# A change to a kernel

A Trainium2 kernel in Tile for eight cores. Each change is traced through the code before it is run; then its result is given, and at the end why.

## The inputs

From the reference program:

~~~python
kernel_name = 'mk_cond_seq_d2_seqx_r4_c5be8f'
~~~

The reference program's inputs, by name, type and shape, before any split over the cores:

~~~text
x: bfloat16 [64, 64, 256]
cond_256: bfloat16 [64, 64]
L0_cond_norm_w: bfloat16 [256, 64]
L0_cond_up_w: bfloat16 [2048, 256]
L0_cond_down_w: bfloat16 [256, 1024]
L1_cond_Wd: bfloat16 [128, 256]
L1_cond_bd: bfloat16 [128]
L1_cond_Wu: bfloat16 [256, 128]
L1_cond_bu: bfloat16 [256]
L1_cond_Wdd: bfloat16 [32768, 64]
L1_cond_bdd: bfloat16 [32768]
L1_cond_Wdu: bfloat16 [32768, 64]
L1_cond_bdu: bfloat16 [32768]
~~~

## The kernel

This version passes the check below. Lines that stand in the diff are not repeated here, as marked.

~~~python
import concourse.bass as bass
import concourse.tile as tile
from concourse import mybir
from concourse.masks import make_identity
AF = mybir.ActivationFunctionType
ALU = mybir.AluOpType
AX = mybir.AxisListType
BF = mybir.dt.bfloat16
F16 = mybir.dt.float16
F32 = mybir.dt.float32
ALL = ("core_a", "core_b", "hbm")
GROUPS = [list(range(8))]
# ... lines 13 to 19 stand in the diff
        "L1_cond_Wdd": (ALL, None),
        "L1_cond_bdd": (ALL,),
        "L1_cond_Wdu": (ALL, None),
        "L1_cond_bdu": (ALL,),
    }
def kernel(tc: tile.TileContext, ins: dict, outs: list) -> None:
    nc = tc.nc
    x = ins["x"]
    cond = ins["cond_256"]
    norm_w = ins["L0_cond_norm_w"]
    up_w = ins["L0_cond_up_w"]
    down_w = ins["L0_cond_down_w"]
    Wd, bd = ins["L1_cond_Wd"], ins["L1_cond_bd"]
    Wu, bu = ins["L1_cond_Wu"], ins["L1_cond_bu"]
    Wdd, bdd = ins["L1_cond_Wdd"], ins["L1_cond_bdd"]
    Wdu, bdu = ins["L1_cond_Wdu"], ins["L1_cond_bdu"]
    out = outs[0]
    E = mybir.EngineType
    with (
        tc.sbuf_pool(name="const", bufs=1) as cp,
        tc.sbuf_pool(name="work", bufs=2) as wp,
# ... lines 41 to 61 stand in the diff
        wu_n = cp.tile([32, 128], BF, name="wu_n")
        bdu_n = cp.tile([32, 128], BF, name="bdu_n")
        bd_sb = cp.tile([128, 1], BF, name="bd_sb")
        bu_sb = cp.tile([128, 256], BF, name="bu_sb")
# ... lines 66 to 98 stand in the diff
                cc.wait_inc(cc.sems[i], 16, acquire=[dst[:]])
# ... lines 100 to 139 stand in the diff
                    for t in range(2):
# ... lines 141 to 266 stand in the diff
                x1v = x1s[t][:].rearrange("q (p t) -> q t p", t=2)
# ... lines 268 to 274 stand in the diff
                    bb = t * 2 + b
                    for dt in range(2):
                        nc.tensor.matmul(
# ... lines 278 to 302 stand in the diff
            sw = cp.tile([128, 1], F32, name="sw")
            nc.vector.reciprocal(out=sw[:], in_=mw[:])
            tq = cp.tile([128, 256], BF, name="tq")
            nc.vector.tensor_scalar(out=tq[:], in0=dnT[:], scalar1=sw[:], scalar2=192.0, op0=ALU.mult, op1=ALU.add)
# ... lines 307 to 362 stand in the diff
~~~

## The check

Each version is built for the chip and then run in the instruction-level simulator with its race detector on. The run must end, and the outputs must be finite and agree with the reference within bounds. A version can fail by a data race, a semaphore race, a deadlock, NaN or inf, wrong values, a read of memory that it has not written, or a refusal by the build. The simulator fills memory that was never written with NaN and refuses most reads of bytes that still belong to an earlier tile. Tile gives a tile its slot at its first write; tiles of one tag take their slots in the order in which the code first writes them, while other ready work may be reordered; a deadlock over slots is found when the kernel is built. The race detector takes semaphore waits and drains, with what follows from them, as order. Queue order serves between TensorE's matmuls and transposes, except in the row-tile case below; on another engine it does not order a compute instruction's write after an earlier compute instruction's read, whatever the distance. It also counts as data races, when nothing orders them, two engines on one PSUM bank and 32-partition quadrant, reads included; two matmuls from different row tiles of one tiling mode into one bank and quadrant; and two Pool instructions in which different Q7 cores both read or both write the same 16 partitions, the cores being counted from each operand's start partition. A wait on an engine's compute instruction covers its earlier compute instructions. Most reads of SBUF or PSUM bytes last written under another tensor's name are refused, padding included.

## Change 1, to the kernel above

~~~diff
--- before.py
+++ after.py
@@ -13,7 +13,6 @@
 def input_shard_spec():
     return {
         "x": (ALL, None, None),
-        "L0_cond_up_w": (ALL, None),
         "L0_cond_down_w": (None, ALL),
         "L1_cond_Wd": (ALL, None),
         "L1_cond_Wu": (ALL, None),
@@ -41,21 +40,21 @@
         tc.psum_pool(name="ps", bufs=2) as pp,
         tc.manual_schedule(engines={E.PE, E.Activation, E.DVE, E.Pool, E.SP}),
     ):
-        upS = [cp.tile([128, 129], F32, name="upS0"), cp.tile([128, 128], F32, name="upS1")]
-        upT = [cp.tile([128, 8, 129], F32, name="upT0"), cp.tile([128, 8, 128], F32, name="upT1")]
+        asum = cp.tile([128, 1], F32, name="asum")
+        asums = cp.tile([128, 8, 1], F32, name="asums")
         dnS = cp.tile([128, 256], BF, name="dnS")
         wdT = cp.tile([128, 8, 256], BF, name="wdT")
         gsrc = [cp.tile([128, 8, 256], BF, name=f"gsrc{w}") for w in range(2)]
         grecv = [cp.tile([128, 8, 256], BF, name=f"grecv{w}") for w in range(2)]
         fin = [cp.tile([128, 256], BF, name=f"fin{t}") for t in range(4)]
         every = [cp.tile([128, 8, 256], BF, name=f"every{t}") for t in range(4)]
-        up_sb = cp.tile([128, 2, 256], BF, name="up_sb")
+        up_sb = [[cp.tile([128, 4, 256], BF, name=f"up_sb{hf}{g}") for g in range(2)] for hf in range(2)]
+        upT = [[cp.tile([128, 2, 512], BF, name=f"upT{hf}{g}") for g in range(2)] for hf in range(2)]
         dn_sb = cp.tile([128, 2, 128], BF, name="dn_sb")
         cond2 = cp.tile([64, 2, 64], BF, name="cond2")
         wdd = cp.tile([128, 32, 64], BF, name="wdd")
         x_sb = cp.tile([128, 4, 256], BF, name="x_sb")
         nw = cp.tile([128, 2, 64], BF, name="nw")
-        cown = cp.tile([8, 2, 64], BF, name="cown")
         wdu = cp.tile([128, 32, 64], BF, name="wdu")
         wd_n = cp.tile([16, 256], BF, name="wd_n")
         bdd_n = cp.tile([16, 256], BF, name="bdd_n")
@@ -66,33 +65,35 @@
         idb = cp.tile([128, 128], BF, name="idb")
         idf = cp.tile([128, 128], F32, name="idf")
         idh = cp.tile([128, 128], F16, name="idh")
-        BD = cp.tile([128, 2, 64], BF, name="BD")
-        BDo = cp.tile([128, 2, 8], BF, name="BDo")
+        cTs = cp.tile([128, 64], BF, name="cTs")
+        cTu = cp.tile([128, 64], BF, name="cTu")
         ones = cp.tile([128, 128], F32, name="ones")
         mhalf = cp.tile([128, 4], F32, name="mhalf")
         warm = cp.tile([128, 8], F32, name="warm")
         wz = cp.tile([128, 512], BF, name="wz")
-        dTp = [cp.tile([128, 2, 128], BF, name=f"dTp{i}") for i in range(2)]
         nc.vector.memset(warm[:], 0.0)
         nc.vector.memset(wz[:], 0.0)
-        nc.scalar.activation(out=warm[:], in_=warm[:], func=AF.Gelu)
-        nc.sync.dma_start(out=up_sb[:], in_=up_w[:, :].rearrange("(j p) d -> p j d", p=128))
-        nc.scalar.dma_start(out=dn_sb[:], in_=down_w[:, :].rearrange("(t p) f -> p t f", p=128))
-        nc.sync.dma_start(out=wdd[:], in_=Wdd[:, :].rearrange("(p j) h -> p j h", j=32))
+        nc.vector.memset(ones[:], 1.0)
+        def up_load(hf, g):
+            r0 = (1024 if g == 0 else 0) + hf * 512
+            nc.sync.dma_start(out=up_sb[hf][g][:], in_=up_w[r0:r0 + 512, :].rearrange("(j p) d -> p j d", p=128))
+        up_load(0, 0)
         nc.scalar.dma_start(out=cond2[:], in_=cond[:, :].rearrange("b (o h) -> b o h", o=1).broadcast_to([64, 2, 64]))
         nc.sync.dma_start(out=x_sb[:], in_=x[:, :, :].rearrange("b s d -> (b s) d").rearrange("(t p) d -> p t d", p=128))
         nc.scalar.dma_start(out=nw[:], in_=norm_w[:, :].rearrange("(t p) h -> p t h", p=128))
-        pid = nc.scalar.partition_id()
-        nc.scalar.dma_start(out=cown[:], in_=cond[bass.ds(pid * 8, 8), :].rearrange("b (o h) -> b o h", o=1).broadcast_to([8, 2, 64]))
-        for tl in (BD, BDo):
-            nc.vector.memset(tl[:], 0.0)
-        nc.vector.memset(ones[:], 1.0)
+        nc.scalar.activation(out=warm[:], in_=warm[:], func=AF.Gelu)
+        up_load(0, 1)
+        nc.sync.dma_start(out=dn_sb[:], in_=down_w[:, :].rearrange("(t p) f -> p t f", p=128))
+        up_load(1, 0)
+        up_load(1, 1)
+        nc.sync.dma_start(out=wdd[:], in_=Wdd[:, :].rearrange("(p j) h -> p j h", j=32))
+        pid = nc.vector.partition_id()
         wps = pp.tile([128, 512], F32, name="wps", tag="gp")
-        for i in range(6):
+        for i in range(5):
             nc.tensor.matmul(wps[:], lhsT=wz[:, 0:128], rhs=wz[:], start=True, stop=True)
         with tc.collective(
-            replica_groups=GROUPS, sems=9,
-            shared_outs=[upT[0][:], upT[1][:], wdT[:], grecv[0][:], grecv[1][:]] + [e[:] for e in every],
+            replica_groups=GROUPS, sems=8,
+            shared_outs=[asums[:], wdT[:], grecv[0][:], grecv[1][:]] + [e[:] for e in every],
         ) as cc:
             def gather(i, dst, src):
                 cc.remote_dma_broadcast_einops(dst[:], src[:], remote_sem=cc.sems[i], repeat="R p f -> S p R f")
@@ -100,40 +101,46 @@
             make_identity(nc, idb[:])
             nc.gpsimd.dma_start(out=bdd_n[:], in_=bdd[:].rearrange("(n d) -> n d", d=256))
             nc.gpsimd.dma_start(out=wd_n[:], in_=Wd[:, :])
-            nc.gpsimd.memset(mhalf[:], -0.5)
-            nc.vector.tensor_copy(out=idf[:], in_=idb[:])
-            nc.vector.tensor_copy(out=idh[:], in_=idb[:])
-            junk2 = cp.tile([128, 256], BF, name="junk2")
-            asum = cp.tile([128, 1], F32, name="asum")
-            nc.scalar.activation(out=junk2[:], in_=dn_sb[:].rearrange("p t f -> p (t f)"), func=AF.Abs, accum_out=asum[:])
-            nc.scalar.copy(out=upS[0][:, 128:129], in_=asum[:])
-            for j in range(2):
-                tpu = pp.tile([128, 2, 128], BF, name="tpu", tag="tr")
-                for dt in range(2):
-                    nc.tensor.transpose(tpu[:, dt, :], up_sb[:, j, dt * 128:(dt + 1) * 128], idb[:])
-                nc.vector.tensor_copy(out=upS[j][:, 0:128].bitcast(BF), in_=tpu[:].rearrange("p t f -> p (t f)"))
-                gather(j, upT[j], upS[j])
-            nc.vector.memset(wdu[:, 0, 0:2], 0.0)
-            for q in range(2):
-                nc.sync.dma_start(out=wdu[:, q * 16:(q + 1) * 16, :], in_=Wdu[q * 2048:(q + 1) * 2048, :].rearrange("(d p) h -> p d h", p=128))
             nc.gpsimd.dma_start(out=bdu_n[:], in_=bdu[:].rearrange("(d n) -> d n", n=128))
             nc.gpsimd.dma_start(out=wu_n[:], in_=Wu[:, :])
-            for i in range(2):
-                nc.gpsimd.memset(dTp[i][:], 0.0)
-            ctp = pp.tile([128, 64], BF, name="ctp", tag="mm")
-            nc.tensor.transpose(ctp[:], cond2[:].rearrange("b j h -> b (j h)"), idb[:64, :64])
-            nc.vector.tensor_scalar(out=BD[0:64, 0, :], in0=ctp[0:64, :], scalar1=0.1, scalar2=None, op0=ALU.mult)
-            nc.vector.tensor_scalar(out=BD[64:128, 1, :], in0=ctp[64:128, :], scalar1=0.1, scalar2=None, op0=ALU.mult)
-            tpd = pp.tile([128, 256], BF, name="tpd", tag="mm")
-            for dt in range(2):
-                nc.tensor.transpose(tpd[:, dt * 128:(dt + 1) * 128], dn_sb[:, dt, :], idb[:])
-            dnT = cp.tile([128, 256], BF, name="dnT")
-            nc.scalar.copy(out=dnT[:], in_=tpd[:])
+            nc.gpsimd.memset(mhalf[:], -0.5)
+            nc.vector.tensor_copy(out=idh[:], in_=idb[:])
+            nc.vector.tensor_copy(out=idf[:], in_=idb[:])
+            ups = {}
+            def up_t(hf, g):
+                tp = pp.tile([128, 2, 4, 128], BF, name="tpu", tag="tr")
+                for k in range(2):
+                    for j in range(4):
+                        nc.tensor.transpose(tp[:, k, j, :], up_sb[hf][g][:, j, k * 128:(k + 1) * 128], idb[:])
+                ups[hf, g] = tp
+            def up_c(hf, g, eng):
+                o, i_ = upT[hf][g][:], ups[hf, g][:].rearrange("p k j f -> p k (j f)")
+                if eng == "v":
+                    nc.vector.tensor_copy(out=o, in_=i_)
+                else:
+                    nc.scalar.copy(out=o, in_=i_)
+            hT = cp.tile([128, 2, 512], BF, name="hT")
+            sc = cp.tile([128, 2, 8], F32, name="sc")
+            xps = {}
+            def x_t(tt):
+                xp = pp.tile([128, 2, 4, 64], BF, name="xp", tag="vp")
+                for dt in range(2):
+                    for u in range(2):
+                        nc.tensor.transpose(xp[:, dt, 2 * u:2 * u + 2, :].rearrange("p b s -> p (b s)"), x_sb[:, tt * 2 + u, dt * 128:(dt + 1) * 128], idb[:])
+                xps[tt] = xp
+            def x_c(tt):
+                for dt in range(2):
+                    nc.vector.tensor_tensor(
+                        out=hT[:, dt, tt * 256:(tt + 1) * 256].rearrange("p (b s) -> p b s", b=4),
+                        in0=xps[tt][:, dt, :, :],
+                        in1=sc[:, dt, tt * 4:(tt + 1) * 4].rearrange("p (b o) -> p b o", o=1).broadcast_to([128, 4, 64]),
+                        op=ALU.mult)
             wT = [cp.tile([128, 2048], BF, name=f"wT{w}") for w in range(2)]
             bases = [cp.tile([128, 32], F32, name=f"base{w}") for w in range(2)]
+            base_n = cp.tile([16, 256], F32, name="base_n")
+            base_un = cp.tile([32, 128], F32, name="base_un")
             def gen_base(w):
                 if w == 0:
-                    base_n = cp.tile([16, 256], F32, name="base_n")
                     nc.vector.scalar_tensor_tensor(out=base_n[:], in0=bdd_n[:], scalar=0.1, in1=wd_n[:], op0=ALU.mult, op1=ALU.add)
                     base_nv = base_n[:].rearrange("n (p t) -> n t p", t=2)
                     bpd = pp.tile([128, 2, 16], F32, name="bpd", tag="mm")
@@ -141,126 +148,108 @@
                         nc.tensor.transpose(bpd[:, t, :], base_nv[:, t, :], idf[:16, :16])
                     nc.vector.tensor_copy(out=bases[0][:].rearrange("p (n t) -> p n t", t=2), in_=bpd[:].rearrange("p t n -> p n t"))
                 else:
-                    base_un = cp.tile([32, 128], F32, name="base_un")
                     nc.vector.scalar_tensor_tensor(out=base_un[:], in0=bdu_n[:], scalar=0.1, in1=wu_n[:], op0=ALU.mult, op1=ALU.add)
                     bpu = pp.tile([128, 32], F32, name="bpu", tag="mm")
                     nc.tensor.transpose(bpu[:], base_un[:], idf[:32, :32])
                     nc.vector.tensor_copy(out=bases[1][:], in_=bpu[:])
-            def gen_t(w, g):
+            def gen_t(w, g, eng="a"):
                 src = wdd if w == 0 else wdu
                 tp = pp.tile([128, 8, 128], BF, name="tp", tag="tr")
                 for i in range(8):
                     e = g * 8 + i
                     nc.tensor.transpose(tp[:, i, :], src[:, 2 * e:2 * e + 2, :].rearrange("p s h -> p (s h)"), idb[:])
                 if w == 0:
-                    nc.scalar.copy(out=wT[0][:].rearrange("q (p j) -> q j p", j=16)[:, g * 8:(g + 1) * 8, :], in_=tp[:])
-                else:
-                    nc.scalar.copy(out=wT[1][:, g * 1024:(g + 1) * 1024], in_=tp[:].rearrange("q i p -> q (i p)"))
-            def gen_m(w, m):
-                mp = pp.tile([128, 4, 2, 64], F32, name="mp", tag="mm")
-                for i in range(4):
-                    e = m * 4 + i
-                    nc.tensor.matmul(mp[:, i, :, :].rearrange("p s b -> p (s b)"), lhsT=wT[w][:, e * 128:(e + 1) * 128], rhs=BD[:].rearrange("p s b -> p (s b)"), start=True, stop=True)
-                k0 = m * 8
-                if w == 0:
-                    o4 = gsrc[0][:].rearrange("p s (k b) -> p k s b", b=8)[:, k0:k0 + 8]
-                else:
-                    o4 = gsrc[1][:].rearrange("p s (b k) -> p k s b", k=32)[:, k0:k0 + 8]
-                nc.vector.tensor_tensor(
-                    out=o4, in0=mp[:].rearrange("p i t (s b) -> p (i t) s b", b=8),
-                    in1=bases[w][:, k0:k0 + 8].rearrange("p (k s b) -> p k s b", s=1, b=1).broadcast_to([128, 8, 8, 8]),
-                    op=ALU.add)
+                    o, i_ = wT[0][:].rearrange("q (p j) -> q j p", j=16)[:, g * 8:(g + 1) * 8, :], tp[:]
+                else:
+                    o, i_ = wT[1][:, g * 1024:(g + 1) * 1024], tp[:].rearrange("q i p -> q (i p)")
+                if eng == "a":
+                    nc.scalar.copy(out=o, in_=i_)
+                else:
+                    nc.vector.tensor_copy(out=o, in_=i_)
+            def gen_m(w, m, engs="vv"):
+                mps = [pp.tile([128, 8, 64], F32, name="mp", tag="mm") for s in range(2)]
+                for i in range(8):
+                    e = m * 8 + i
+                    for s in range(2):
+                        nc.tensor.matmul(mps[s][:, i, :], lhsT=wT[w][s * 64:(s + 1) * 64, e * 128:(e + 1) * 128], rhs=cTs[s * 64:(s + 1) * 64, :], start=True, stop=True)
+                for s in range(2):
+                    ks = slice(m * 16 + s, (m + 1) * 16, 2)
+                    if w == 0:
+                        o4 = gsrc[0][:].rearrange("p s (k b) -> p k s b", b=8)[:, ks]
+                    else:
+                        o4 = gsrc[1][:].rearrange("p s (b k) -> p k s b", k=32)[:, ks]
+                    bs = bases[w][:, ks].rearrange("p (k s b) -> p k s b", s=1, b=1).broadcast_to([128, 8, 8, 8])
+                    if engs[s] == "v":
+                        nc.vector.tensor_tensor(out=o4, in0=mps[s][:].rearrange("p k (s b) -> p k s b", b=8), in1=bs, op=ALU.add)
+                    else:
+                        gt = wp.tile([128, 512], BF, name="gt", tag="gt")
+                        nc.scalar.copy(out=gt[:], in_=mps[s][:].rearrange("p k c -> p (k c)"))
+                        nc.gpsimd.tensor_tensor(out=o4, in0=gt[:].rearrange("p (k s b) -> p k s b", s=8, b=8), in1=bs, op=ALU.add)
             def gen_x(w):
                 cc.remote_dma_broadcast_einops(grecv[w][:], gsrc[w][:], remote_sem=cc.sems[2 + w], rearrange="R p S f -> S p R f")
                 cc.wait_inc(cc.sems[2 + w], 16, acquire=[grecv[w][:]])
-            gen_base(0)
-            gen_t(0, 0)
-            gen_t(0, 1)
-            ss = cp.tile([128, 4], F32, name="ss")
-            for t in range(4):
-                junk = wp.tile([128, 256], BF, name="junk")
-                nc.scalar.activation(out=junk[:], in_=x_sb[:, t, :], func=AF.Square, accum_out=ss[:, t:t + 1])
-            nwp = pp.tile([128, 128], BF, name="nwp", tag="mm")
-            nc.tensor.transpose(nwp[:], nw[:].rearrange("p t h -> p (t h)"), idb[:])
-            nwT = cp.tile([128, 128], BF, name="nwT")
-            nc.vector.tensor_copy(out=nwT[:], in_=nwp[:])
-            cop = pp.tile([128, 8], BF, name="cop", tag="mm")
-            nc.tensor.transpose(cop[:], cown[:].rearrange("b j h -> b (j h)"), idb[:8, :8])
-            nc.vector.tensor_copy(out=BDo[0:64, 0, :], in_=cop[0:64, :])
-            nc.vector.tensor_copy(out=BDo[64:128, 1, :], in_=cop[64:128, :])
-            scp = pp.tile([128, 2, 8], F32, name="scp", tag="mm")
-            nc.tensor.matmul(scp[:].rearrange("p t b -> p (t b)"), lhsT=nwT[:], rhs=BDo[:].rearrange("p t b -> p (t b)"), start=True, stop=True)
-            sc = cp.tile([128, 2, 8], F32, name="sc")
-            nc.vector.tensor_scalar(out=sc[:], in0=scp[:], scalar1=1.0, scalar2=None, op0=ALU.add)
-            hT = cp.tile([128, 2, 512], BF, name="hT")
-            for tt in range(2):
-                xp = pp.tile([128, 2, 4, 64], BF, name="xp", tag="tr")
-                for dt in range(2):
-                    for u in range(2):
-                        nc.tensor.transpose(xp[:, dt, 2 * u:2 * u + 2, :].rearrange("p b s -> p (b s)"), x_sb[:, tt * 2 + u, dt * 128:(dt + 1) * 128], idb[:])
-                for dt in range(2):
-                    nc.vector.tensor_tensor(
-                        out=hT[:, dt, tt * 256:(tt + 1) * 256].rearrange("p (b s) -> p b s", b=4),
-                        in0=xp[:, dt, :, :],
-                        in1=sc[:, dt, tt * 4:(tt + 1) * 4].rearrange("p (b o) -> p b o", o=1).broadcast_to([128, 4, 64]),
-                        op=ALU.mult)
-            ms = cp.tile([128, 4], F32, name="ms")
-            nc.vector.tensor_scalar(out=ms[:], in0=ss[:], scalar1=1.0 / 256, scalar2=1e-6, op0=ALU.mult, op1=ALU.add)
-            r = cp.tile([128, 4], F32, name="r")
-            nc.gpsimd.tensor_tensor(out=r[:], in0=ms[:], in1=mhalf[:], op=ALU.pow)
-            gen_m(0, 0)
-            gen_m(0, 1)
-            hs, gps, vps, qqs, dqs, x1s, x1bs, qTs, x1Ts = {}, {}, {}, {}, {}, {}, {}, {}, {}
-            upv = [
-                upT[0][:, :, 0:128].bitcast(BF).rearrange("p r (t f) -> p r t f", t=2),
-                upT[1][:].bitcast(BF).rearrange("p r (t f) -> p r t f", t=2),
-            ]
+            hs, qqs, dqs, x1s, x1bs, qTs, x1Ts, vg, ms_, tps, dTs = ({} for _ in range(11))
             e0 = cp.tile([128, 4], F32, name="e0")
             rm = cp.tile([128, 4], F32, name="rm")
             mw = cp.tile([128, 1], F32, name="mw")
+            ss = cp.tile([128, 4], F32, name="ss")
+            ms = cp.tile([128, 4], F32, name="ms")
+            r = cp.tile([128, 4], F32, name="r")
             def U(t, hf):
                 if hf == 0:
-                    hs[t] = wp.tile([128, 1024], BF, name="h", tag="h", bufs=3)
+                    hs[t] = wp.tile([128, 1026], BF, name="h", tag="h", bufs=4)
                 gp = pp.tile([128, 512], F32, name="gp", tag="gp")
                 vp = pp.tile([128, 512], F32, name="vp", tag="vp")
-                for k in range(2):
-                    nc.tensor.matmul(gp[:].rearrange("p (r f) -> p r f", r=4), lhsT=hT[:, k, t * 128:(t + 1) * 128], rhs=upv[hf][:, 4:8, k, :], start=(k == 0), stop=(k == 1))
-                for k in range(2):
-                    nc.tensor.matmul(vp[:].rearrange("p (r f) -> p r f", r=4), lhsT=hT[:, k, t * 128:(t + 1) * 128], rhs=upv[hf][:, 0:4, k, :], start=(k == 0), stop=(k == 1))
+                for g, ps in ((0, gp), (1, vp)):
+                    for k in range(2):
+                        nc.tensor.matmul(ps[:], lhsT=hT[:, k, t * 128:(t + 1) * 128], rhs=upT[hf][g][:, k, :], start=(k == 0), stop=(k == 1))
                 gl = wp.tile([128, 512], BF, name="gl", tag="gl")
                 nc.scalar.activation(out=gl[:], in_=gp[:], func=AF.Gelu, scale=r[:, t:t + 1])
-                return vp, gl
-            def H(t, hf, vg):
-                vp, gl = vg
+                vg[t, hf] = (vp, gl)
+            def H(t, hf):
+                vp, gl = vg[t, hf]
                 nc.vector.tensor_tensor(out=hs[t][:, hf * 512:(hf + 1) * 512], in0=vp[:], in1=gl[:], op=ALU.mult)
-            def R(t):
+            def R(t, hf):
+                if hf == 0:
+                    nc.vector.tensor_reduce(out=hs[t][:, 1024:1025], in_=hs[t][:, 0:512], axis=AX.X, op=ALU.max, apply_absolute_value=True)
+                    return
                 am = wp.tile([128, 1], F32, name="am", tag="am")
-                nc.vector.tensor_reduce(out=am[:], in_=hs[t][:], axis=AX.X, op=ALU.max, apply_absolute_value=True)
+                nc.vector.tensor_reduce(out=am[:], in_=hs[t][:, 512:1025], axis=AX.X, op=ALU.max, apply_absolute_value=True)
                 m = wp.tile([128, 1], F32, name="m", tag="m")
                 nc.vector.tensor_scalar(out=m[:], in0=am[:], scalar1=e0[:, t:t + 1], scalar2=1.0 / 127.0, op0=ALU.max, op1=ALU.mult)
                 s_ = wp.tile([128, 1], F32, name="s_", tag="s_")
                 nc.vector.reciprocal(out=s_[:], in_=m[:])
                 qqs[t] = wp.tile([128, 1024], F16, name="qq", tag="qq")
-                nc.vector.tensor_scalar(out=qqs[t][:], in0=hs[t][:], scalar1=s_[:], scalar2=1536.0, op0=ALU.mult, op1=ALU.add)
-                dqs[t] = wp.tile([128, 1], F32, name="dq", tag="dq")
+                dqs[t] = wp.tile([128, 1], F32, name="dq", tag="dq", bufs=4)
+                if t < 3:
+                    nc.gpsimd.tensor_scalar(out=qqs[t][:], in0=hs[t][:, 0:1024], scalar1=s_[:], scalar2=1536.0, op0=ALU.mult, op1=ALU.add)
+                else:
+                    for u in range(2):
+                        nc.vector.tensor_scalar(out=qqs[t][:, u * 512:(u + 1) * 512], in0=hs[t][:, u * 512:(u + 1) * 512], scalar1=s_[:], scalar2=1536.0, op0=ALU.mult, op1=ALU.add)
                 nc.gpsimd.tensor_tensor(out=dqs[t][:], in0=m[:], in1=rm[:, t:t + 1], op=ALU.mult)
             def Q(t):
-                tp = pp.tile([128, 8, 128], F16, name="tpq", tag="tr")
-                for j in range(8):
-                    nc.tensor.transpose(tp[:, j, :], qqs[t][:, j * 128:(j + 1) * 128], idh[:])
                 qTs[t] = wp.tile([128, 8, 128], BF, name="qT", tag="qT")
                 if t < 3:
+                    tp = pp.tile([128, 8, 128], F16, name="tpq", tag="tr")
+                    for j in range(8):
+                        nc.tensor.transpose(tp[:, j, :], qqs[t][:, j * 128:(j + 1) * 128], idh[:])
                     nc.scalar.activation(out=qTs[t][:], in_=tp[:], func=AF.Copy, bias=-1536.0)
                 else:
-                    nc.vector.tensor_scalar(out=qTs[t][:, 0:5, :], in0=tp[:, 0:5, :], scalar1=-1536.0, scalar2=None, op0=ALU.add)
-                    nc.scalar.activation(out=qTs[t][:, 5:8, :], in_=tp[:, 5:8, :], func=AF.Copy, bias=-1536.0)
+                    for u in range(2):
+                        tp = pp.tile([128, 4, 128], F16, name="tpq", tag="tr")
+                        for j in range(4):
+                            nc.tensor.transpose(tp[:, j, :], qqs[t][:, (u * 4 + j) * 128:(u * 4 + j + 1) * 128], idh[:])
+                        if u == 0:
+                            nc.scalar.activation(out=qTs[t][:, 0:4, :], in_=tp[:], func=AF.Copy, bias=-1536.0)
+                        else:
+                            nc.vector.tensor_scalar(out=qTs[t][:, 4:8, :], in0=tp[:], scalar1=-1536.0, scalar2=None, op0=ALU.add)
             def D(t):
                 dp = pp.tile([128, 256], F32, name="dp", tag="mm")
                 for j in range(8):
-                    nc.tensor.matmul(dp[:], lhsT=qTs[t][:, j, :], rhs=wdT[:, 2 * (j % 4) + j // 4, :], start=(j == 0), stop=(j == 7))
-                x1s[t] = wp.tile([128, 256], BF, name="x1", tag="x1")
+                    nc.tensor.matmul(dp[:], lhsT=qTs[t][:, j, :], rhs=wdT[:, j, :], start=(j == 0), stop=(j == 7))
+                x1s[t] = wp.tile([128, 256], BF, name="x1", tag="x1", bufs=4)
                 nc.vector.scalar_tensor_tensor(out=x1s[t][:], in0=dp[:], scalar=dqs[t][:], in1=x_sb[:, t, :], op0=ALU.mult, op1=ALU.add)
-                x1bs[t] = wp.tile([128, 256], F32, name="x1b", tag="x1b")
+                x1bs[t] = wp.tile([128, 256], F32, name="x1b", tag="x1b", bufs=4)
                 nc.gpsimd.tensor_tensor(out=x1bs[t][:], in0=x1s[t][:], in1=bu_sb[:], op=ALU.add)
             def X(t):
                 xtp = pp.tile([128, 2, 128], BF, name="xtp", tag="tr")
@@ -268,7 +257,10 @@
                 for dt in range(2):
                     nc.tensor.transpose(xtp[:, dt, :], x1v[:, dt, :], idb[:])
                 x1Ts[t] = wp.tile([128, 2, 128], BF, name="x1T", tag="x1T")
-                nc.scalar.copy(out=x1Ts[t][:], in_=xtp[:])
+                if t < 3:
+                    nc.scalar.copy(out=x1Ts[t][:], in_=xtp[:])
+                else:
+                    nc.vector.tensor_copy(out=x1Ts[t][:], in_=xtp[:])
             def N(t):
                 np_ = pp.tile([128, 128], F32, name="np_", tag="mm")
                 for b in range(2):
@@ -278,25 +270,60 @@
                             np_[:, b * 64:(b + 1) * 64],
                             lhsT=grecv[0][:].rearrange("p r (n t b) -> p (r n) t b", b=8, t=2)[:, :, dt, bb],
                             rhs=x1Ts[t][:, dt, b * 64:(b + 1) * 64], start=(dt == 0), stop=(dt == 1))
-                nc.scalar.activation(
-                    out=dTp[t % 2][:].rearrange("p b (k s) -> p (b k) s", s=64)[:, 0:4:3, :],
-                    in_=np_[:].rearrange("p (b s) -> p b s", b=2), func=AF.Relu, bias=bd_sb[:])
+                dTs[t] = wp.tile([128, 128], BF, name="dT", tag="dT", bufs=4)
+                nc.scalar.activation(out=dTs[t][:], in_=np_[:], func=AF.Relu, bias=bd_sb[:])
             def P(t):
                 upp = pp.tile([128, 256], F32, name="upp", tag="mm")
                 for b in range(2):
                     bb = t * 2 + b
-                    nc.tensor.matmul(upp[:].rearrange("p (r k) -> p r k", r=8), lhsT=dTp[t % 2][:, b, :], rhs=grecv[1][:].rearrange("p r (b k) -> p r b k", b=8)[:, :, bb, :], start=(b == 0), stop=(b == 1))
+                    nc.tensor.matmul(upp[b * 64:(b + 1) * 64, :].rearrange("p (r k) -> p r k", r=8), lhsT=dTs[t][:, b * 64:(b + 1) * 64], rhs=grecv[1][:].rearrange("p r (b k) -> p r b k", b=8)[:, :, bb, :], start=True, stop=True)
                 nc.vector.tensor_tensor(out=fin[t][:], in0=upp[:], in1=x1bs[t][:], op=ALU.add)
-                gather(5 + t, every[t], fin[t])
+                gather(4 + t, every[t], fin[t])
                 ofl = out[:, :, :].rearrange("b s d -> (b s) d").rearrange("(r t p) d -> t p r d", r=8, t=4)
                 nc.sync.dma_start(out=ofl[t], in_=every[t][:])
-            a = U(0, 0)
-            gen_m(0, 2)
-            gen_m(0, 3)
-            gen_x(0)
-            H(0, 0, a)
+            up_t(0, 0)
+            up_c(0, 0, "v")
+            ctp = pp.tile([128, 64], BF, name="ctp", tag="mm")
+            nc.tensor.transpose(ctp[:], cond2[:].rearrange("b j h -> b (j h)"), idb[:64, :64])
+            nwp = pp.tile([128, 128], BF, name="nwp", tag="mm")
+            nc.tensor.transpose(nwp[:], nw[:].rearrange("p t h -> p (t h)"), idb[:])
+            nc.vector.tensor_copy(out=cTu[:], in_=ctp[:])
+            nwT = cp.tile([128, 128], BF, name="nwT")
+            nc.vector.tensor_copy(out=nwT[:], in_=nwp[:])
+            x_t(0)
+            scps = [pp.tile([128, 64], F32, name="scp", tag="mm") for dt in range(2)]
+            for dt in range(2):
+                nc.tensor.matmul(scps[dt][:], lhsT=nwT[dt * 64:(dt + 1) * 64, :], rhs=cTu[dt * 64:(dt + 1) * 64, :], start=True, stop=True)
+            for dt in range(2):
+                nc.vector.tensor_scalar(out=sc[:, dt, :], in0=scps[dt][:, bass.ds(pid * 8, 8)], scalar1=1.0, scalar2=None, op0=ALU.add)
+            x_c(0)
+            nc.vector.tensor_scalar(out=cTs[:], in0=cTu[:], scalar1=0.1, scalar2=None, op0=ALU.mult)
+            up_t(0, 1)
+            up_c(0, 1, "v")
+            x_t(1)
+            for t in range(4):
+                junk = wp.tile([128, 256], BF, name="junk")
+                nc.scalar.activation(out=junk[:], in_=x_sb[:, t, :], func=AF.Square, accum_out=ss[:, t:t + 1])
+            nc.vector.tensor_scalar(out=ms[:], in0=ss[:], scalar1=1.0 / 256, scalar2=1e-6, op0=ALU.mult, op1=ALU.add)
+            nc.gpsimd.tensor_tensor(out=r[:], in0=ms[:], in1=mhalf[:], op=ALU.pow)
+            x_c(1)
+            junk2 = cp.tile([128, 256], BF, name="junk2")
+            nc.scalar.activation(out=junk2[:], in_=dn_sb[:].rearrange("p t f -> p (t f)"), func=AF.Abs, accum_out=asum[:])
+            gather(0, asums, asum)
+            U(0, 0)
+            up_t(1, 0)
+            up_c(1, 0, "a")
+            H(0, 0)
+            tpd = pp.tile([128, 256], BF, name="tpd", tag="mm")
+            for dt in range(2):
+                nc.tensor.transpose(tpd[:, dt * 128:(dt + 1) * 128], dn_sb[:, dt, :], idb[:])
+            dnT = cp.tile([128, 256], BF, name="dnT")
+            nc.vector.tensor_copy(out=dnT[:], in_=tpd[:])
+            up_t(1, 1)
+            up_c(1, 1, "v")
+            R(0, 0)
             smp = pp.tile([128, 8], F32, name="smp", tag="mm")
-            nc.tensor.matmul(smp[:], lhsT=ones[:], rhs=upT[0][:, :, 128:129].rearrange("p r o -> p (r o)"), start=True, stop=True)
+            nc.tensor.matmul(smp[:], lhsT=ones[:], rhs=asums[:].rearrange("p r o -> p (r o)"), start=True, stop=True)
             sms = cp.tile([128, 1], F32, name="sms")
             nc.vector.tensor_reduce(out=sms[:], in_=smp[:], axis=AX.X, op=ALU.add)
             nc.vector.tensor_scalar(out=mw[:], in0=sms[:], scalar1=1.0 / (256 * 1024), scalar2=1e-5, op0=ALU.mult, op1=ALU.max)
@@ -307,56 +334,66 @@
             tq2 = cp.tile([128, 256], BF, name="tq2")
             nc.vector.tensor_scalar(out=tq2[:], in0=tq[:], scalar1=193.0, scalar2=191.0, op0=ALU.min, op1=ALU.max)
             nc.vector.tensor_scalar(out=dnS[:], in0=tq2[:], scalar1=-192.0, scalar2=None, op0=ALU.add)
-            gather(4, wdT, dnS)
+            gather(1, wdT, dnS)
+            nc.vector.memset(wdu[:, 0, 0:2], 0.0)
+            for q in range(2):
+                nc.sync.dma_start(out=wdu[:, q * 16:(q + 1) * 16, :], in_=Wdu[q * 2048:(q + 1) * 2048, :].rearrange("(d p) h -> p d h", p=128))
+            nc.gpsimd.dma_start(out=bu_sb[:], in_=bu[:].rearrange("(o d) -> o d", o=1).broadcast_to([128, 256]))
+            nc.gpsimd.dma_start(out=bd_sb[:], in_=bd[:].rearrange("(p o) -> p o", o=1))
             ir = cp.tile([128, 4], F32, name="ir")
             nc.vector.reciprocal(out=ir[:], in_=r[:])
             nc.vector.tensor_scalar(out=e0[:], in0=ir[:], scalar1=1e-5, scalar2=None, op0=ALU.mult)
             nc.vector.tensor_scalar(out=rm[:], in0=r[:], scalar1=mw[:], scalar2=None, op0=ALU.mult)
-            nc.gpsimd.dma_start(out=bu_sb[:], in_=bu[:].rearrange("(o d) -> o d", o=1).broadcast_to([128, 256]))
-            nc.gpsimd.dma_start(out=bd_sb[:], in_=bd[:].rearrange("(p o) -> p o", o=1))
-            b_ = U(0, 1)
-            H(0, 1, b_)
-            a = U(1, 0)
-            R(0)
-            H(1, 0, a)
+            U(0, 1)
+            gen_base(0)
+            gen_t(0, 0)
+            H(0, 1)
+            gen_t(0, 1)
+            R(0, 1)
+            U(1, 0)
+            gen_m(0, 0)
+            H(1, 0)
+            R(1, 0)
+            U(1, 1)
+            Q(0)
+            gen_m(0, 1)
+            H(1, 1)
+            gen_x(0)
+            R(1, 1)
+            U(2, 0)
             gen_base(1)
             gen_t(1, 0)
-            b_ = U(1, 1)
+            H(2, 0)
+            D(0)
             gen_t(1, 1)
-            H(1, 1, b_)
-            Q(0)
+            R(2, 0)
+            U(2, 1)
             gen_m(1, 0)
+            X(0)
+            H(2, 1)
+            Q(1)
             gen_m(1, 1)
-            R(1)
-            gen_m(1, 2)
-            gen_m(1, 3)
+            R(2, 1)
             gen_x(1)
-            a = U(2, 0)
-            H(2, 0, a)
-            D(0)
-            b_ = U(2, 1)
-            X(0)
-            Q(1)
-            H(2, 1, b_)
             N(0)
-            R(2)
-            a = U(3, 0)
+            U(3, 0)
+            D(1)
+            H(3, 0)
+            X(1)
+            U(3, 1)
+            R(3, 0)
+            H(3, 1)
+            Q(2)
+            N(1)
+            R(3, 1)
             P(0)
-            H(3, 0, a)
-            D(1)
-            b_ = U(3, 1)
-            X(1)
-            Q(2)
-            H(3, 1, b_)
-            N(1)
-            R(3)
+            D(2)
             P(1)
-            D(2)
             X(2)
+            Q(3)
             N(2)
+            D(3)
             P(2)
-            Q(3)
-            D(3)
             X(3)
             N(3)
             P(3)
~~~

### Trace

1. Hunks in order.
   - Shard spec: `L0_cond_up_w` loses its entry.
   - Tiles: `upS` goes. `asum`, `asums`, four `up_sb` and four `upT` come in. `cown`, `BD`, `BDo` and `dTp` go, and `cTs` and `cTu` come in.
   - Loads: `up_load` four times, other DMAs reordered, and `pid` taken on `nc.vector`. `sems=8`, with eight `shared_outs`.
   - Set-up: the gathers of `upS` go; `up_t`, `up_c`, `x_t` and `x_c` are added. `xp` moves to tag `vp`.
   - `gen_m` uses K=64 halves into two `mp` tiles.
   - `U` reads local `upT`. `R` is split in halves with a bf16 column 1024. The Pool engine makes `qq` for t<3. `Q(3)` is split.
   - `D` indexes `wdT` by `j`. `N` writes `dTs`, and `P` uses two column tiles.
   - Sum, quantisation and order: `asums` feeds `smp`, the gather indices change, and the main schedule is new.

2. Up weights. The old per-core `up_sb` held 2·128 rows, so the whole tensor has 2048 rows. `cond` has no spec entry in the printed list, yet the old code indexed it by `pid * 8`, so a missing entry means replicated. `r0 = (1024 if g == 0 else 0) + hf * 512` gives 1024, 0, 1536, 512, each for 512 rows, ending at 2048 at most. `tp[:, k, j, :]` holds d-block k by row j·128+p, 2·4·128·2 = 2048 bytes, one bank. `up_c` flattens (j f) to 512, so `rhs=upT[hf][g][:, k, :]` is N=512. g=0 feeds `gp`, the gate, which formerly came from ranks 4 to 7, rows 1024 on. The mapping agrees.

3. Does `wdT[:, j, :]` match the new hidden order? Old chunk hf·4+r held rows r·256+hf·128, hence the index 2·(j%4)+j//4. The new chunk j holds rows 128j to 128j+127, and rank j's `dnS` is the down slice of columns 128j on. The plain index is what the new order needs.

4. Semaphores. `gather(0, asums, asum)`, `gather(1, wdT, dnS)`, `cc.sems[2 + w]` for w=0,1 and `gather(4 + t, ...)` for t=0..3 give 0 to 7, each once, with eight entries. Every gathered destination (`asums`, `wdT`, both `grecv`, four `every`) is listed in `shared_outs`. Every core runs the same sequence, so no core waits on an unsent item. `asums` rows are one fp32; `smp` reads [128, 8], written by all eight ranks and acquired in `gather`.

5. Scale path. `cTu` is `ctp`, with condition h on partitions 0-63 and again on 64-127. `lhsT=nwT[dt*64:(dt+1)*64, :]` and `rhs=cTu[dt*64:...]` start on the same partition, 0 or 64, a legal row tile. Different row tiles of one tiling mode may not write one bank and quadrant unordered: `scps[0]` and `scps[1]` are both live until their reads, so they hold the two `mm` slots, two banks. Their predecessors `ctp` and `nwp` are read by the two DVE copies printed before.
   `scps[dt][:, bass.ds(pid * 8, 8)]` reads 8 of 64 columns at a register offset, the last at 56..63. The register belongs to the vector engine, which runs the instruction. fp32 at multiples of 32 bytes is aligned as the Trainium skill's SBUF page asks. The result equals the former product with `cown`.

6. `gen_m`, m=0: e=0..7; `mps[0][:, i, :]` takes row tile 0 and `mps[1]` row tile 64, each 8·64·4 = 2048 bytes, one bank each. `ks = slice(0, 16, 2)` gives k=0,2,..,14 for s=0, and 1,..,15 for s=1, that is k=2e+s. m=1 gives 16 to 31. `gsrc[0]` has 256/8 = 32 values of k, so all are covered. The old block-diagonal gave the same k order.
   Can a later row tile reach a bank while an earlier one writes? The next tile in the slot waits for the DVE add that read it, and that add waited for the matmuls. Each matmul has `start=True` and no accumulation, so cleared bits do no harm. The default `engs="vv"` leaves the `gt` branch unused.

7. PSUM tags `gp`, `vp`, `tr`, `mm` at two slots make eight banks. `vp` order: `xp`(0), `xp`(1), `vp` of U(0,0). `x_c(0)` and `x_c(1)` both stand before `U(0, 0)`. `mm` order: ctp, nwp, scp×2, tpd, smp, bpd, mp×2, mp×2, bpu, dp(0) and on; each pair is read in the code before the next needs its slot. `tr` holds one tile with its copy right after; `Q(3)` takes two in turn. No cyclic wait over slots appears.

8. Work tags. `qq` has two slots: `R(2,1)` follows `Q(0)` and `Q(1)`, and `R(3,1)` follows `Q(2)`. `qT`: Q0, D0, Q1, D1, Q2, D2, Q3, D3, never more than two live. `gl`: every `U` is followed by its `H` before the next `U`. `h`, `dq`, `x1`, `x1b` and `dT` have four slots for four t.

9. `R`. `hs[t]` has 1026 columns. `R(t, 0)` reads 0..511 and writes column 1024. `R(t, 1)` reads `512:1025`, that is the second half written by `H(t, 1)`, and column 1024. Column 1025 is never read. The maximum of bf16 values is exact in bf16, so rounding costs nothing. Would the builder refuse a bf16 reduce output? The operation is a maximum, not an addition, so nothing accumulates at low precision; what the builder's check covers is not printed, and some doubt remains.
   `e0`, `rm` and `mw` are written before `R(0, 1)`.

10. Pool's `tensor_scalar` for `qqs[t]` has SBUF operands, a [P,1] fp32 scalar and fp16 output; 1536 gives integer steps as before. All Pool operands start at partition 0, so the cores keep their own partitions. `dqs` on Pool is read by DVE in `D`, a tracked dependency.

11. `P`. b=0 writes partitions 0-63 and b=1 64-127, N=8·32=256, K=128. The PSUM page allows different column tiles in one bank on disjoint partitions; the quadrants differ, so neither `start=True` clears the other's bits. Rows b·64+s match the token order of `fin[t]`. `N` fills all 128 columns of `dTs[t]`, so no zero padding is needed, and the removed memsets take no wait away.

12. Remaining reads before writes. `bu_sb` and `bd_sb` load before `D(0)` and `N(0)`. `wdu` loads before `gen_t(1, 0)`. `r` precedes `U(0, 0)`, and `idf` precedes `gen_base(0)`. All are on tracked tiles. New SBUF in `up_sb` and `upT` is 16 KiB per partition against `upS`/`upT` removed; the total is near half the limit.

13. Weighing. No ordering, slot, index or value fault was met. The riskiest new access is the register-offset PSUM read `scps[dt][:, bass.ds(pid * 8, 8)]`, closed by `pid = nc.vector.partition_id()` on the same engine and by the 64-column width. Next are the bf16 maximum and the four-byte gather, where only unseen builder rules could object. The forecast is a pass.

Verdict before the run: it passes the check (chance of passing: 77 in 100).

### Result

The version passed the check.

## Why change 1 passed

A near version failed with a data race:

~~~text
concourse.bass_interp.WorkerRaceCondition: Worker process crashed during simulation: 1 (exit code 1), 2 (exit code 1), 3 (exit code 1), 4 (exit code 1), 5 (exit code 1), 6 (exit code 1), 7 (exit code 1), 8 (exit code 1)
[cut]
~~~

From that version to this one (the hunks that bear on the fault; 2 others are left out):

~~~diff
--- before.py
+++ after.py
@@ -167,22 +167,23 @@
                 else:
                     nc.vector.tensor_copy(out=o, in_=i_)
-            def gen_m(w, m, eng="v"):
-                mp = pp.tile([128, 4, 2, 64], F32, name="mp", tag="mm")
-                for i in range(4):
-                    e = m * 4 + i
+            def gen_m(w, m, engs="vv"):
+                mps = [pp.tile([128, 8, 64], F32, name="mp", tag="mm") for s in range(2)]
+                for i in range(8):
+                    e = m * 8 + i
                     for s in range(2):
-                        nc.tensor.matmul(mp[:, i, s, :], lhsT=wT[w][s * 64:(s + 1) * 64, e * 128:(e + 1) * 128], rhs=cTs[s * 64:(s + 1) * 64, :], start=True, stop=True)
-                k0 = m * 8
-                if w == 0:
-                    o4 = gsrc[0][:].rearrange("p s (k b) -> p k s b", b=8)[:, k0:k0 + 8]
-                else:
-                    o4 = gsrc[1][:].rearrange("p s (b k) -> p k s b", k=32)[:, k0:k0 + 8]
-                bs = bases[w][:, k0:k0 + 8].rearrange("p (k s b) -> p k s b", s=1, b=1).broadcast_to([128, 8, 8, 8])
-                if eng == "v":
-                    nc.vector.tensor_tensor(out=o4, in0=mp[:].rearrange("p i t (s b) -> p (i t) s b", b=8), in1=bs, op=ALU.add)
-                else:
-                    gt = wp.tile([128, 512], BF, name="gt", tag="gt")
-                    nc.scalar.copy(out=gt[:], in_=mp[:].rearrange("p i t c -> p (i t c)"))
-                    nc.gpsimd.tensor_tensor(out=o4, in0=gt[:].rearrange("p (k s b) -> p k s b", s=8, b=8), in1=bs, op=ALU.add)
+                        nc.tensor.matmul(mps[s][:, i, :], lhsT=wT[w][s * 64:(s + 1) * 64, e * 128:(e + 1) * 128], rhs=cTs[s * 64:(s + 1) * 64, :], start=True, stop=True)
+                for s in range(2):
+                    ks = slice(m * 16 + s, (m + 1) * 16, 2)
+                    if w == 0:
+                        o4 = gsrc[0][:].rearrange("p s (k b) -> p k s b", b=8)[:, ks]
+                    else:
+                        o4 = gsrc[1][:].rearrange("p s (b k) -> p k s b", k=32)[:, ks]
+                    bs = bases[w][:, ks].rearrange("p (k s b) -> p k s b", s=1, b=1).broadcast_to([128, 8, 8, 8])
+                    if engs[s] == "v":
+                        nc.vector.tensor_tensor(out=o4, in0=mps[s][:].rearrange("p k (s b) -> p k s b", b=8), in1=bs, op=ALU.add)
+                    else:
+                        gt = wp.tile([128, 512], BF, name="gt", tag="gt")
+                        nc.scalar.copy(out=gt[:], in_=mps[s][:].rearrange("p k c -> p (k c)"))
+                        nc.gpsimd.tensor_tensor(out=o4, in0=gt[:].rearrange("p (k s b) -> p k s b", s=8, b=8), in1=bs, op=ALU.add)
             def gen_x(w):
                 cc.remote_dma_broadcast_einops(grecv[w][:], gsrc[w][:], remote_sem=cc.sems[2 + w], rearrange="R p S f -> S p R f")
@@ -291,8 +292,9 @@
             nc.vector.tensor_copy(out=nwT[:], in_=nwp[:])
             x_t(0)
-            scp = pp.tile([128, 2, 64], F32, name="scp", tag="mm")
+            scps = [pp.tile([128, 64], F32, name="scp", tag="mm") for dt in range(2)]
             for dt in range(2):
-                nc.tensor.matmul(scp[:, dt, :], lhsT=nwT[dt * 64:(dt + 1) * 64, :], rhs=cTu[dt * 64:(dt + 1) * 64, :], start=True, stop=True)
-            nc.vector.tensor_scalar(out=sc[:], in0=scp[:, :, bass.ds(pid * 8, 8)], scalar1=1.0, scalar2=None, op0=ALU.add)
+                nc.tensor.matmul(scps[dt][:], lhsT=nwT[dt * 64:(dt + 1) * 64, :], rhs=cTu[dt * 64:(dt + 1) * 64, :], start=True, stop=True)
+            for dt in range(2):
+                nc.vector.tensor_scalar(out=sc[:, dt, :], in0=scps[dt][:, bass.ds(pid * 8, 8)], scalar1=1.0, scalar2=None, op0=ALU.add)
             x_c(0)
             nc.vector.tensor_scalar(out=cTs[:], in0=cTu[:], scalar1=0.1, scalar2=None, op0=ALU.mult)
~~~

The change could most easily have broken where two K=64 products run on different row tiles of the array. Operands on partitions 0 to 63 and 64 to 127 use row tiles 0 and 64.

In the near version both wrote one PSUM tile. `scp`, written as `scp[:, dt, :]`, is [128, 2, 64] fp32, 512 bytes in one bank. `mp[:, i, s, :]` shares one 2 KiB bank between s=0 and s=1. The columns are disjoint, but bank and quadrants are the same.

The Trainium skill's PSUM page bars different row tiles from one bank at the same time, and the check adds that TensorE queue order does not serve across row tiles of one tiling mode in one bank and quadrant. The near run ended in `WorkerRaceCondition`. The printed part of its message names no pair; `scp`, earlier in the code, is likely first, and `mp` has the same form.

Here `scps = [pp.tile([128, 64], F32, name="scp", tag="mm") for dt in range(2)]` and `mps = [pp.tile([128, 8, 64], F32, name="mp", tag="mm") for s in range(2)]` give each row tile its own tile. Tag `mm` has two slots, so both live tiles occupy separate banks. A later tile in a slot waits for the DVE reader of the earlier one, and that reader waited for its matmuls.

In `P`, both matmuls use K=128 and differ in column tile, partitions 0 to 63 and 64 to 127, so one bank is allowed there.

On a chip. No chip run of this version is shown, and a pass in the simulator leaves that open.

The trace in hindsight. The forecast was right. Steps 5 and 6 decided it: they name the row-tile hazard and close it with two live `scps` tiles, two `mps` tiles and the wait on the slot's reader. Recounted: `mps` tiles are 8·64·4 = 2048 bytes each, `up_sb` and `upT` together 16 KiB, and eight semaphores are used once each.



Step 13 ranks the register-offset read as riskiest, while the near run shows that the two-bank split was the delicate point. The pass settles the doubt in step 9 about the bf16 `ALU.max` output and the doubt in step 13 about the four-byte gather, for the builder and simulator only.

To carry over. When a K=128 matmul is split into two K=64 matmuls on partitions 0 to 63 and 64 to 127 and nothing orders the two, check that the two row tiles write different PSUM banks or quadrants; disjoint columns of one bank and quadrant are not enough.
